# A change to a kernel

A Trainium2 kernel in Tile for eight cores. Each change is traced through the code before it is run; then its result is given, and at the end why.

## The reference

~~~python
import numpy as np
import jax
import jax.numpy as jnp
def _softmax(x, axis=-1):
    return jax.nn.softmax(x, axis=axis)
def _gelu(x):
    return jax.nn.gelu(x, approximate=True)
def _silu(x):
    return jax.nn.silu(x)
def _sigmoid(x):
    return jax.nn.sigmoid(x)
def _layernorm(x, axis=-1, eps=1e-05):
    m = jnp.mean(x, axis=axis, keepdims=True)
    v = jnp.var(x, axis=axis, keepdims=True)
    return (x - m) / jnp.sqrt(v + eps)
def _scatter_add(tgt, idx, src, axis=0):
    return tgt.at[idx].add(src)
def _segment_sum(src, seg, n):
    return jax.ops.segment_sum(src, seg, n)
kernel_name = 'mk_seq_preln_d1_jaxref_r8_57d99f'
def setup_float32(seed: int=0):
    np.random.seed(seed)
    _w = jnp.asarray
    def _L0_attn_setup():
        import jax, jax.numpy as jnp
        import numpy as np
        D = 128
        HEAD_DIM = 64
        NHEADS = D // HEAD_DIM
        def _attention(x, wq_w, wq_b, wk_w, wk_b, wv_w, wv_b, wo_w, wo_b):
            B, S, _ = x.shape
            q = x @ wq_w.T + wq_b
            k = x @ wk_w.T + wk_b
            v = x @ wv_w.T + wv_b
            q = q.reshape(B, S, NHEADS, HEAD_DIM).transpose(0, 2, 1, 3)
            k = k.reshape(B, S, NHEADS, HEAD_DIM).transpose(0, 2, 1, 3)
            v = v.reshape(B, S, NHEADS, HEAD_DIM).transpose(0, 2, 1, 3)
            scale = jnp.sqrt(jnp.asarray(HEAD_DIM, dtype=x.dtype))
            logits = jnp.einsum('bhik,bhjk->bhij', q, k) / scale
            A = jax.nn.softmax(logits, axis=-1)
            preout = jnp.einsum('bhij,bhjd->bhid', A, v)
            preout = preout.transpose(0, 2, 1, 3).reshape(B, S, D)
            return preout @ wo_w.T + wo_b
        key = jax.random.key(0)
        ks = jax.random.split(key, 9)
        B, S = (4, 256)
        scale = 1.0 / np.sqrt(D)
        inp = {'x': jax.random.normal(ks[0], (B, S, D), dtype=jnp.float32)}
        names = ['wq', 'wk', 'wv', 'wo']
        for i, n in enumerate(names):
            inp[n + '_w'] = jax.random.normal(ks[1 + 2 * i], (D, D), dtype=jnp.float32) * scale
            inp[n + '_b'] = jax.random.normal(ks[2 + 2 * i], (D,), dtype=jnp.float32) * scale
        return inp
    _L0_attn_in = _L0_attn_setup()
    def _L0_ffn_setup():
        import jax, jax.numpy as jnp
        import numpy as np
        BLOCK = 16
        _GRID = jnp.array([0.0, 0.5, 1.0, 1.5, 2.0, 3.0, 4.0, 6.0], dtype=jnp.float32)
        _MID = jnp.array([0.25, 0.75, 1.25, 1.75, 2.5, 3.5, 5.0], dtype=jnp.float32)
        def fp4_quant_dequant(x):
            shape = x.shape
            xb = x.reshape(shape[:-1] + (shape[-1] // BLOCK, BLOCK))
            scale = jnp.max(jnp.abs(xb), axis=-1, keepdims=True) / 6.0
            scale = jnp.maximum(scale, jnp.float32(1e-12))
            xn = xb / scale
            idx = jnp.searchsorted(_MID, jnp.abs(xn))
            q = _GRID[idx] * jnp.sign(xn) * scale
            return q.reshape(shape)
        def fp4_linear(x, w):
            xq = fp4_quant_dequant(x)
            wq = fp4_quant_dequant(w)
            return jnp.einsum('bsk,nk->bsn', xq, wq)
        key = jax.random.key(0)
        k1, k2, k3, k4 = jax.random.split(key, 4)
        H, I = (128, 352)
        x = jax.random.normal(k1, (4, 512, H), dtype=jnp.float32)
        w_gate = jax.random.normal(k2, (I, H), dtype=jnp.float32) * 0.02
        w_up = jax.random.normal(k3, (I, H), dtype=jnp.float32) * 0.02
        w_down = jax.random.normal(k4, (H, I), dtype=jnp.float32) * 0.02
        return {'x': x, 'w_gate': w_gate, 'w_up': w_up, 'w_down': w_down}
    _L0_ffn_in = _L0_ffn_setup()
    _d = {'L0_attn_x': _L0_attn_in['x'], 'L0_attn_wq_w': _L0_attn_in['wq_w'], 'L0_attn_wq_b': _L0_attn_in['wq_b'], 'L0_attn_wk_w': _L0_attn_in['wk_w'], 'L0_attn_wk_b': _L0_attn_in['wk_b'], 'L0_attn_wv_w': _L0_attn_in['wv_w'], 'L0_attn_wv_b': _L0_attn_in['wv_b'], 'L0_attn_wo_w': _L0_attn_in['wo_w'], 'L0_attn_wo_b': _L0_attn_in['wo_b'], 'L0_ffn_w_gate': _L0_ffn_in['w_gate'], 'L0_ffn_w_up': _L0_ffn_in['w_up'], 'L0_ffn_w_down': _L0_ffn_in['w_down']}
    _x0 = _d['L0_attn_x']
    _d['L0_attn_x'] = jax.random.normal(jax.random.fold_in(jax.random.key(0), 1), (16, 512, 128), dtype=_x0.dtype)
    del _x0
    return _d
def reference_float32(L0_attn_x, L0_attn_wq_w, L0_attn_wq_b, L0_attn_wk_w, L0_attn_wk_b, L0_attn_wv_w, L0_attn_wv_b, L0_attn_wo_w, L0_attn_wo_b, L0_ffn_w_gate, L0_ffn_w_up, L0_ffn_w_down):
    def _L0_attn_ref(x, wq_w, wq_b, wk_w, wk_b, wv_w, wv_b, wo_w, wo_b):
        import jax, jax.numpy as jnp
        import numpy as np
        D = 128
        HEAD_DIM = 64
        NHEADS = D // HEAD_DIM
        def _attention(x, wq_w, wq_b, wk_w, wk_b, wv_w, wv_b, wo_w, wo_b):
            B, S, _ = x.shape
            q = x @ wq_w.T + wq_b
            k = x @ wk_w.T + wk_b
            v = x @ wv_w.T + wv_b
            q = q.reshape(B, S, NHEADS, HEAD_DIM).transpose(0, 2, 1, 3)
            k = k.reshape(B, S, NHEADS, HEAD_DIM).transpose(0, 2, 1, 3)
            v = v.reshape(B, S, NHEADS, HEAD_DIM).transpose(0, 2, 1, 3)
            scale = jnp.sqrt(jnp.asarray(HEAD_DIM, dtype=x.dtype))
            logits = jnp.einsum('bhik,bhjk->bhij', q, k) / scale
            A = jax.nn.softmax(logits, axis=-1)
            preout = jnp.einsum('bhij,bhjd->bhid', A, v)
            preout = preout.transpose(0, 2, 1, 3).reshape(B, S, D)
            return preout @ wo_w.T + wo_b
        return _attention(x, wq_w, wq_b, wk_w, wk_b, wv_w, wv_b, wo_w, wo_b)
    def _L0_ffn_ref(x, w_gate, w_up, w_down):
        import jax, jax.numpy as jnp
        import numpy as np
        BLOCK = 16
        _GRID = jnp.array([0.0, 0.5, 1.0, 1.5, 2.0, 3.0, 4.0, 6.0], dtype=jnp.float32)
        _MID = jnp.array([0.25, 0.75, 1.25, 1.75, 2.5, 3.5, 5.0], dtype=jnp.float32)
        def fp4_quant_dequant(x):
            shape = x.shape
            xb = x.reshape(shape[:-1] + (shape[-1] // BLOCK, BLOCK))
            scale = jnp.max(jnp.abs(xb), axis=-1, keepdims=True) / 6.0
            scale = jnp.maximum(scale, jnp.float32(1e-12))
            xn = xb / scale
            idx = jnp.searchsorted(_MID, jnp.abs(xn))
            q = _GRID[idx] * jnp.sign(xn) * scale
            return q.reshape(shape)
        def fp4_linear(x, w):
            xq = fp4_quant_dequant(x)
            wq = fp4_quant_dequant(w)
            return jnp.einsum('bsk,nk->bsn', xq, wq)
        gate = fp4_linear(x, w_gate)
        y = fp4_linear(x, w_up)
        h = jax.nn.silu(gate) * y
        return fp4_linear(h, w_down)
    x = L0_attn_x
    x = x + _L0_attn_ref(_layernorm(x, axis=-1), L0_attn_wq_w, L0_attn_wq_b, L0_attn_wk_w, L0_attn_wk_b, L0_attn_wv_w, L0_attn_wv_b, L0_attn_wo_w, L0_attn_wo_b)
    x = x + _L0_ffn_ref(_layernorm(x, axis=-1), L0_ffn_w_gate, L0_ffn_w_up, L0_ffn_w_down)
    return x
_drawn_inputs = setup_float32
def setup_float32(seed=0):
    import zlib
    import numpy as np
    out = dict(_drawn_inputs(seed))
    spreads = {}
    factors = {'L0_attn_wq_b': 5.414,
     'L0_attn_wk_b': 8.0,
     'L0_ffn_w_gate': 5.815,
     'L0_ffn_w_up': 5.686,
     'L0_ffn_w_down': 5.723}
    for name, (base, spread) in spreads.items():
        noise = np.random.default_rng([zlib.crc32(name.encode()), seed]).standard_normal(out[name].shape)
        drawn = base * np.exp(spread * noise) if base else spread * noise
        out[name] = jnp.asarray(drawn.astype(out[name].dtype))
    for name, factor in factors.items():
        out[name] = (out[name] * factor).astype(out[name].dtype)
    return out
def setup_inputs():
    return {k: jnp.asarray(v).astype(jnp.bfloat16) for k, v in setup_float32(0).items()}
def reference(**inputs):
    out = reference_float32(**{k: v.astype(jnp.float32) for k, v in inputs.items()})
    return jax.tree.map(lambda v: v.astype(jnp.bfloat16), out)
~~~

## The kernel

This version passes the check below.

~~~python
import concourse.tile as tile
import concourse.bass as bass
from concourse import mybir
F32, F16, BF16 = mybir.dt.float32, mybir.dt.float16, mybir.dt.bfloat16
A = mybir.AluOpType
AF = mybir.ActivationFunctionType
AX = mybir.AxisListType
CORES = ("core_a", "core_b", "hbm")
ONE_DOWN = 1.0 - 2.0**-12
ONES16 = 0.007826805114746094
def input_shard_spec():
    return {
        "L0_attn_x": (CORES, None, None),
        "L0_ffn_w_gate": (CORES, None),
        "L0_ffn_w_up": (CORES, None),
        "L0_ffn_w_down": (("core_a", "core_b"), "hbm"),
    }
def kernel(tc, ins, outs):
    nc = tc.nc
    x_in = ins["L0_attn_x"]
    out = outs[0]
    V, S, G, T = nc.vector, nc.scalar, nc.gpsimd, nc.tensor
    from contextlib import ExitStack
    ctx = ExitStack()
    with ctx:
        cst = ctx.enter_context(tc.sbuf_pool(name="cst", bufs=1))
        wk = ctx.enter_context(tc.sbuf_pool(name="wk", bufs=3))
        ps = ctx.enter_context(tc.psum_pool(name="ps", bufs=2))
        ps1 = ctx.enter_context(tc.psum_pool(name="ps1", bufs=1))
        def pt(tag, shape, dt, name):
            return (ps1 if tag in ("m", "t") else ps).tile(shape, dt, name=name, tag=tag)
        x_sb = cst.tile([128, 2, 4, 128], BF16, name="x_sb")
        w_sb = {n: cst.tile([128, 128], BF16, name=n + "_sb") for n in ("wq", "wk", "wv", "wo")}
        bq = cst.tile([128, 1], BF16, name="bq")
        bk = cst.tile([128, 1], BF16, name="bk")
        bo = cst.tile([128, 1], BF16, name="bo")
        bv = cst.tile([128, 1], BF16, name="bv")
        wf = cst.tile([128, 176], BF16, name="wf")
        V.memset(wf[:], 0.0)
        def load_x(b, eng):
            eng.dma_start(out=x_sb[:, b], in_=x_in[b].rearrange("(p t) f -> p t f", t=4))
        def load_b(t, n, eng):
            with nc.allow_non_contiguous_dma(reason="small bias"):
                eng.dma_start(out=t[:], in_=ins[f"L0_attn_{n}_b"][:].rearrange("(d o) -> d o", o=1))
        load_x(0, nc.sync)
        load_x(1, nc.scalar)
        for n, e in (("wq", nc.sync), ("wk", nc.scalar), ("wv", nc.sync), ("wo", nc.scalar)):
            e.dma_start(out=w_sb[n][:], in_=ins[f"L0_attn_{n}_w"][:, :])
        load_b(bq, "wq", nc.sync)
        load_b(bk, "wk", nc.scalar)
        nc.sync.dma_start(out=wf[0:44, 0:128], in_=ins["L0_ffn_w_gate"][:, :])
        nc.scalar.dma_start(out=wf[44:88, 0:128], in_=ins["L0_ffn_w_up"][:, :])
        nc.sync.dma_start(out=wf[96:128, :], in_=ins["L0_ffn_w_down"][:, :])
        load_b(bv, "wv", nc.sync)
        load_b(bo, "wo", nc.sync)
        idb = cst.tile([128, 128], BF16, name="idb")
        idh = cst.tile([128, 128], F16, name="idh")
        cen = cst.tile([128, 128], BF16, name="cen")
        mhalf = cst.tile([128, 8], F32, name="mhalf")
        qT = cst.tile([128, 2, 2, 512], F16, name="qT")
        kT = cst.tile([128, 2, 2, 512], F16, name="kT")
        va = cst.tile([128, 2, 4, 2, 65], F16, name="va")
        mcz = cst.tile([128, 4, 4, 128], F16, name="mcz")
        hq = cst.tile([128, 8, 384], BF16, name="hq")
        wfq = cst.tile([128, 192], F16, name="wfq")
        def late_consts():
            G.memset(va[:, :, :, :, 64:65], 1.0)
            G.memset(wfq[:, 176:192], 0.0)
            G.memset(cen[:], -1.0 / 128)
            G.affine_select(out=cen[:], in_=cen[:], compare_op=A.not_equal, fill=127.0 / 128, base=0, pattern=[[-1, 128]], channel_multiplier=1)
            G.memset(hq[:].rearrange("p i (c j) -> p i c j", c=2)[:, :, :, 176:192], 0.0)
        bqs = cst.tile([128, 1], F32, name="bqs")
        bkf = cst.tile([128, 1], F32, name="bkf")
        bvf = cst.tile([128, 1], F32, name="bvf")
        bob = cst.tile([128, 128], BF16, name="bob")
        xn = cst.tile([128, 2, 4, 128], F16, name="xn")
        st = cst.tile([128, 8, 6], F32, name="st")
        mv = cst.tile([128, 8, 2], F32, name="mv")
        rs1 = cst.tile([128, 8], F32, name="rs1")
        def ln_stats(b):
            for t in range(4):
                i = b * 4 + t
                V.bn_stats(out=st[:, i, :], in_=x_sb[:, b, t, :])
            if b == 0:
                V.tensor_copy(out=idh[:], in_=idb[:])
            for t in range(4):
                i = b * 4 + t
                V.bn_aggr(out=mv[:, i, :], in_=st[:, i, :])
            sl = slice(b * 4, b * 4 + 4)
            V.tensor_scalar(out=rs1[:, sl], in0=mv[:, sl, 1], scalar1=1e-5, scalar2=None, op0=A.add)
            G.tensor_tensor(out=rs1[:, sl], in0=rs1[:, sl], in1=mhalf[:, sl], op=A.pow)
        def ln_norm(b):
            for t in range(4):
                i = b * 4 + t
                V.tensor_scalar(out=xn[:, b, t, :], in0=x_sb[:, b, t, :], scalar1=mv[:, i, 0:1], scalar2=rs1[:, i:i + 1],
                                op0=A.subtract, op1=A.mult)
        wT = {}
        def w_trans(n):
            p = pt("t", [128, 128], BF16, "p_wt")
            T.transpose(p[:], w_sb[n][:], idb[:])
            wT[n] = cst.tile([128, 128], BF16, name=n + "T")
            S.copy(out=wT[n][:], in_=p[:])
        xT = cst.tile([128, 2, 512], BF16, name="xT")
        xnT = cst.tile([128, 2, 512], F16, name="xnT")
        def x_trans(b):
            p = pt("t", [128, 4, 128], BF16, "p_xT")
            for t in range(4):
                T.transpose(p[:, t, :], x_sb[:, b, t, :], idb[:])
            V.tensor_copy(out=xT[:, b, :], in_=p[:].rearrange("p t f -> p (t f)"))
        def xn_trans(b):
            p = pt("m", [128, 4, 128], F16, "p_xnT")
            for t in range(4):
                T.transpose(p[:, t, :], xn[:, b, t, :], idh[:])
            V.tensor_copy(out=xnT[:, b, :], in_=p[:].rearrange("p t f -> p (t f)"))
        def qk(b):
            pq = pt("X", [128, 512], F32, "p_q")
            T.matmul(pq[:], lhsT=wT["wq"][:], rhs=xnT[:, b, :], start=True, stop=True)
            pk = pt("X", [128, 512], F32, "p_k")
            T.matmul(pk[:], lhsT=wT["wk"][:], rhs=xnT[:, b, :], start=True, stop=True)
            for h in range(2):
                hs = slice(h * 64, h * 64 + 64)
                if b == 0 and h == 0:
                    V.tensor_scalar(out=kT[0:64, b, h, :], in0=pk[hs, :], scalar1=bkf[hs, :], scalar2=None, op0=A.add)
                S.activation(out=qT[0:64, b, h, :], in_=pq[hs, :], func=AF.Identity, scale=0.125, bias=bqs[hs, :])
                if b == 1 or h == 1:
                    S.activation(out=kT[0:64, b, h, :], in_=pk[hs, :], func=AF.Identity, bias=bkf[hs, :])
        def vproj(b):
            pv = pt("o", [128, 4, 2, 64], F32, "p_v")
            for t in range(4):
                T.matmul(pv[:, t].rearrange("p h d -> p (h d)"), lhsT=xnT[:, b, t * 128:(t + 1) * 128], rhs=wT["wv"][:], start=True, stop=True)
            S.copy(out=va[:, b, :, :, 0:64], in_=pv[:])
        on = cst.tile([128, 2, 4, 128], F16, name="on")
        exs = {}
        state = {}
        def att_max(u, steps=range(4)):
            b, h = divmod(u, 2)
            for t in steps:
                pl = pt("L", [128, 512], F32, "pl")
                T.matmul(pl[:], lhsT=qT[:, b, h, t * 128:(t + 1) * 128], rhs=kT[:, b, h, :], start=True, stop=True)
                V.tensor_reduce(out=mcz[:, u, t, 64:65], in_=pl[:], axis=AX.X, op=A.max, negate=True)
        def att_row(u):
            b, h = divmod(u, 2)
            pr = pt("m", [128, 512], F16, "p_mr")
            for t in range(4):
                T.transpose(pr[:, t * 128:(t + 1) * 128], mcz[:, u, t, :], idh[:])
            V.tensor_copy(out=qT[64:65, b, h, :], in_=pr[64:65, :])
        def att_exp(u, steps=range(4)):
            b, h = divmod(u, 2)
            if u not in exs:
                exs[u] = wk.tile([128, 4, 512], F16, name="ex")
            ex = exs[u]
            for t in steps:
                pe = pt("X", [128, 512], F32, "pe")
                T.matmul(pe[:], lhsT=kT[:, b, h, t * 128:(t + 1) * 128], rhs=qT[:, b, h, :], start=True, stop=True)
                state["exp"] = S.activation(out=ex[:, t, :], in_=pe[:], func=AF.Exp)
        def att_out(u):
            b, h = divmod(u, 2)
            ex = exs[u]
            po = pt("o", [128, 4, 65], F32, "p_o")
            for t in range(4):
                for j in range(4):
                    T.matmul(po[:, t, :], lhsT=ex[:, j, t * 128:(t + 1) * 128], rhs=va[:, b, j, h, :], start=(j == 0), stop=(j == 3))
            ri = wk.tile([128, 4, 1], F32, name="ri")
            V.reciprocal(out=ri[:], in_=po[:, :, 64:65])
            V.tensor_tensor(out=on[:, b, :, h * 64:h * 64 + 64], in0=po[:, :, 0:64], in1=ri[:].broadcast_to([128, 4, 64]), op=A.mult)
        wr = cst.tile([128, 8, 184], F16, name="wr")
        wsend = cst.tile([128, 184], F16, name="wsend")
        wdC = cst.tile([128, 4, 32], F16, name="wdC")
        def quant_w():
            v = wf[:].rearrange("p (b k) -> p b k", k=16)
            am = wk.tile([128, 11, 1], F32, name="amw")
            V.tensor_reduce(out=am[:, :, 0], in_=v, axis=AX.X, op=A.max, apply_absolute_value=True)
            s = wk.tile([128, 11, 1], F32, name="sw")
            V.tensor_scalar(out=s[:], in0=am[:], scalar1=1.0 / 6, scalar2=1e-12, op0=A.mult, op1=A.max)
            iv = wk.tile([128, 11, 1], F32, name="ivw")
            V.reciprocal(out=iv[:], in_=s[:])
            xv = wk.tile([128, 176], F32, name="xvw")
            V.scalar_tensor_tensor(out=xv[:].rearrange("p (b k) -> p b k", k=16), in0=v, scalar=ONE_DOWN,
                                   in1=iv[:].broadcast_to([128, 11, 16]), op0=A.mult, op1=A.mult)
            fp4_round(xv[:], 176, s[:].broadcast_to([128, 11, 16]), wfq[:, 0:176].rearrange("p (b k) -> p b k", k=16), "w")
            p = pt("t", [128, 3, 128], F16, "p_w")
            T.transpose(p[:, 0, :], wfq[:, 0:128], idh[:])
            T.transpose(p[0:64, 1, :], wfq[:, 128:192], idh[:])
            T.transpose(p[64:128, 1, :], wfq[:, 0:64], idh[:])
            T.transpose(p[:, 2, :], wfq[:, 64:192], idh[:])
            V.tensor_copy(out=wsend[:, 0:88], in_=p[:, 0, 0:88])
            V.tensor_copy(out=wsend[:, 88:184].rearrange("p (a n) -> p a n", a=3), in_=p[:, :, 96:128])
        def send_w():
            with tc.collective(replica_groups=[list(range(8))], shared_outs=[wr[:]], sems=1) as cc:
                (recv,) = cc.sems
                inc = cc.remote_dma_broadcast_einops(wr[:], wsend[:], remote_sem=recv, repeat="R p f -> S p R f")
                cc.wait_inc(recv, 16, acquire=[wr[:]])
            G.tensor_copy(out=wdC[0:64], in_=wr[0:64, 0::2, 120:152])
            G.tensor_copy(out=wdC[64:128], in_=wr[64:128, 1::2, 120:152])
        def fp4_round(xnv, n, s_b, dst, tag):
            E = wk.tile([128, n], BF16, name="E" + tag)
            S.activation(out=E[:], in_=xnv, func=AF.Abs, scale=512.0)
            V.tensor_scalar(out=E[:], in0=E[:], scalar1=640.0, scalar2=None, op0=A.max)
            t = wk.tile([128, n], F16, name="t" + tag)
            V.tensor_tensor(out=t[:], in0=xnv, in1=E[:], op=A.add)
            q = wk.tile([128, n], BF16, name="q" + tag)
            V.tensor_tensor(out=q[:], in0=t[:], in1=E[:], op=A.subtract)
            G.tensor_tensor(out=dst, in0=q[:].rearrange("p (b k) -> p b k", k=16), in1=s_b, op=A.mult)
        onT = cst.tile([128, 2, 512], F16, name="onT")
        xqT = cst.tile([128, 2, 512], F16, name="xqT")
        woh = cst.tile([128, 128], F16, name="woh")
        wol = cst.tile([128, 128], F16, name="wol")
        y = cst.tile([128, 2, 4, 128], BF16, name="y")
        NOSYNC = mybir.DependencyInfo(mybir.DependencyClass.NoSync, mybir.DependencyReason.DATA)
        rs2s = {}
        def wo_center():
            p = pt("t", [128, 128], F32, "p_woc")
            T.matmul(p[:], lhsT=w_sb["wo"][:], rhs=cen[:], start=True, stop=True)
            S.copy(out=woh[:], in_=p[:])
            V.tensor_tensor(out=wol[:], in0=p[:], in1=woh[:], op=A.subtract)
        def ln2(b):
            p = pt("t", [128, 4, 128], F16, "p_onT")
            for t in range(4):
                T.transpose(p[:, t, :], on[:, b, t, :], idh[:])
            S.activation(out=onT[:, b, :], in_=p[:].rearrange("p t f -> p (t f)"), func=AF.Identity, bias=bvf[:])
            px = pt("o", [128, 4, 128], F32, "p_x1")
            for t in range(4):
                ts_ = slice(t * 128, (t + 1) * 128)
                T.matmul(px[:, t, :], lhsT=xT[:, b, ts_], rhs=cen[:], start=True, stop=False)
                T.matmul(px[:, t, :], lhsT=bob[:], rhs=cen[:], start=False, stop=False)
                T.matmul(px[:, t, :], lhsT=onT[:, b, ts_], rhs=wol[:], start=False, stop=False)
                T.matmul(px[:, t, :], lhsT=onT[:, b, ts_], rhs=woh[:], start=False, stop=True)
            xc = wk.tile([128, 4, 128], F32, name="xc")
            S.copy(out=xc[:], in_=px[:])
            ss = wk.tile([128, 4], F32, name="ss")
            junk = wk.tile([128, 128], F16, name="junk")
            for t in range(4):
                S.activation(out=junk[:], in_=px[:, t, :], func=AF.Square, accum_out=ss[:, t:t + 1])
            va2 = wk.tile([128, 4], F32, name="va2")
            G.tensor_scalar(out=va2[:], in0=ss[:], scalar1=1.0 / 128, scalar2=1e-5, op0=A.mult, op1=A.add)
            rs2 = wk.tile([128, 4], F32, name="rs2")
            rs2s[b] = rs2
            G.tensor_tensor(out=rs2[:], in0=va2[:], in1=mhalf[:, 0:4], op=A.pow)
            am = wk.tile([128, 4, 8], F32, name="amx")
            V.tensor_reduce(out=am[:], in_=xc[:].rearrange("p t (b k) -> p t b k", k=16), axis=AX.X, op=A.max, apply_absolute_value=True)
            sd = wk.tile([128, 4, 1], F32, name="sd")
            V.scalar_tensor_tensor(out=sd[:, :, 0], in0=va2[:], scalar=1e-12, in1=rs2[:], op0=A.mult, op1=A.mult)
            s = wk.tile([128, 4, 8], F32, name="sx")
            V.scalar_tensor_tensor(out=s[:], in0=am[:], scalar=1.0 / 6, in1=sd[:].broadcast_to([128, 4, 8]), op0=A.mult, op1=A.max)
            iv = wk.tile([128, 32, 1], F32, name="ivx")
            s32 = s[:].rearrange("p t (b o) -> p (t b) o", o=1)
            V.reciprocal(out=iv[:], in_=s32)
            xv = wk.tile([128, 512], F32, name="xvx")
            V.tensor_tensor(out=xv[:].rearrange("p (b k) -> p b k", k=16), in0=xc[:].rearrange("p t (b k) -> p (t b) k", k=16),
                            in1=iv[:].broadcast_to([128, 32, 16]), op=A.mult)
            xq = wk.tile([128, 4, 128], F16, name="xq")
            fp4_round(xv[:], 512, s32.broadcast_to([128, 32, 16]), xq[:].rearrange("p t (b k) -> p (t b) k", k=16), "x")
            p = pt("t", [128, 4, 128], F16, "p_xqT")
            for t in range(4):
                T.transpose(p[:, t, :], xq[:, t, :], idh[:])
            V.tensor_copy(out=xqT[:, b, :], in_=p[:].rearrange("p t f -> p (t f)"))
        def ffn_up(b, ts, xeng=G, qeng=G):
            n = len(ts)
            hh = wk.tile([128, 704], F32, name="hh")
            for u, t in enumerate(ts):
                lt = xqT[:, b, t * 128:(t + 1) * 128]
                pg = pt("L", [128, 352], F32, "pg")
                T.matmul(pg[:], lhsT=lt, rhs=wr[:, :, 0:44], start=True, stop=True)
                pu = pt("X", [128, 352], F32, "pu")
                T.matmul(pu[:], lhsT=lt, rhs=wr[:, :, 44:88], start=True, stop=True)
                sg = wk.tile([128, 352], F32, name="sg")
                si = S.activation(out=sg[:], in_=pg[:], func=AF.Silu, scale=rs2s[b][:, t:t + 1])
                tc.add_manual_dep(si.ins, state["exp"].ins.name, NOSYNC, reason="exp before silu")
                V.scalar_tensor_tensor(out=hh[:, u * 352:(u + 1) * 352], in0=pu[:], scalar=rs2s[b][:, t:t + 1], in1=sg[:], op0=A.mult, op1=A.mult)
            N = 352 * n
            hv = hh[:, 0:N].rearrange("p (b k) -> p b k", k=16)
            am = wk.tile([128, 44, 1], F32, name="amh")
            V.tensor_reduce(out=am[:, 0:22 * n, 0], in_=hv, axis=AX.X, op=A.max, apply_absolute_value=True)
            s = wk.tile([128, 44, 1], F32, name="sh")
            V.tensor_scalar(out=s[:, 0:22 * n], in0=am[:, 0:22 * n], scalar1=1.0 / 6, scalar2=1e-12, op0=A.mult, op1=A.max)
            iv = wk.tile([128, 44, 1], F32, name="ivh")
            V.reciprocal(out=iv[:, 0:22 * n], in_=s[:, 0:22 * n])
            xv = wk.tile([128, 704], F32, name="xvh")
            xeng.tensor_tensor(out=xv[:, 0:N].rearrange("p (b k) -> p b k", k=16), in0=hv, in1=iv[:, 0:22 * n].broadcast_to([128, 22 * n, 16]), op=A.mult)
            E = wk.tile([128, 704], BF16, name="Eh")
            S.activation(out=E[:, 0:N], in_=xv[:, 0:N], func=AF.Abs, scale=512.0)
            V.tensor_scalar(out=E[:, 0:N], in0=E[:, 0:N], scalar1=640.0, scalar2=None, op0=A.max)
            tt = wk.tile([128, 704], F16, name="th")
            V.tensor_tensor(out=tt[:, 0:N], in0=xv[:, 0:N], in1=E[:, 0:N], op=A.add)
            q = wk.tile([128, 704], BF16, name="qh")
            V.tensor_tensor(out=q[:, 0:N], in0=tt[:, 0:N], in1=E[:, 0:N], op=A.subtract)
            for u, t in enumerate(ts):
                qeng.tensor_tensor(out=hq[:, b * 4 + t].rearrange("p (c j) -> p c j", c=2)[:, :, 0:176].rearrange("p c (b k) -> p c b k", k=16),
                                in0=q[:, u * 352:(u + 1) * 352].rearrange("p (c b k) -> p c b k", c=2, k=16),
                                in1=s[:, u * 22:(u + 1) * 22, :].rearrange("p (c b) o -> p c b o", c=2).broadcast_to([128, 2, 11, 16]), op=A.mult)
        def ffn_down(b, ts):
            for t in ts:
                hrow = hq[:, b * 4 + t]
                ph = pt("mt"[t % 2], [128, 3, 128], BF16, "p_hT")
                for c in range(3):
                    T.transpose(ph[:, c, :], hrow[:, c * 128:(c + 1) * 128], idb[:])
                hT = wk.tile([128, 3, 128], BF16, name="hT")
                S.copy(out=hT[:], in_=ph[:])
                py = pt("o", [128, 128], F32, "p_y")
                T.matmul(py[:], lhsT=idb[:], rhs=x_sb[:, b, t, :], start=True, stop=False)
                T.matmul(py[:], lhsT=bob[:], rhs=idb[:], start=False, stop=False)
                T.matmul(py[:], lhsT=onT[:, b, t * 128:(t + 1) * 128], rhs=wT["wo"][:], start=False, stop=False)
                T.matmul(py[:], lhsT=hT[:, 0, :], rhs=wr[:, 0::2, 88:120], start=False, stop=False)
                T.matmul(py[:], lhsT=hT[:, 1, :], rhs=wdC[:].rearrange("p a n -> p (a n)"), start=False, stop=False)
                T.matmul(py[:], lhsT=hT[:, 2, :], rhs=wr[:, 1::2, 152:184], start=False, stop=True)
                S.copy(out=y[:, b, t, :], in_=py[:])
        E_ = mybir.EngineType
        with tc.manual_schedule(engines={E_.DVE, E_.Activation, E_.Pool, E_.PE}):
            V.memset(mhalf[:], -0.5)
            V.memset(qT[64:128].rearrange("p a b f -> p (a b f)").bitcast(F32), 0.0)
            G.memset(idb[:], 0.0)
            G.memset(kT[64:128].rearrange("p a b f -> p (a b f)").bitcast(F32), 0.0)
            G.affine_select(out=idb[:], in_=idb[:], compare_op=A.not_equal, fill=1.0, base=0, pattern=[[-1, 128]], channel_multiplier=1)
            V.memset(mcz[:].rearrange("p a b f -> p (a b f)").bitcast(F32), 0.0)
            G.memset(kT[64:65].rearrange("p a b f -> p (a b f)").bitcast(F32), ONES16)
            ln_stats(0)
            w_trans("wq")
            w_trans("wk")
            ln_stats(1)
            ln_norm(0)
            xn_trans(0)
            V.tensor_scalar(out=bqs[:], in0=bq[:], scalar1=0.125, scalar2=None, op0=A.mult)
            V.tensor_copy(out=bkf[:], in_=bk[:])
            qk(0)
            ln_norm(1)
            w_trans("wv")
            att_max(0, (0, 1))
            xn_trans(1)
            att_max(0, (2, 3))
            qk(1)
            late_consts()
            vproj(0)
            att_max(1, (0,))
            att_row(0)
            att_max(1, (1,))
            att_exp(0, (0,))
            att_max(1, (2,))
            att_exp(0, (1,))
            quant_w()
            att_exp(0, (2,))
            att_max(1, (3,))
            att_exp(0, (3,))
            x_trans(0)
            w_trans("wo")
            att_max(2, (0,))
            att_row(1)
            send_w()
            att_exp(1, (0,))
            att_max(2, (1,))
            att_exp(1, (1,))
            V.tensor_copy(out=bvf[:], in_=bv[:])
            V.tensor_copy(out=bob[:], in_=bo[:].broadcast_to([128, 128]))
            att_out(0)
            att_exp(1, (2,))
            wo_center()
            att_max(2, (2,))
            att_exp(1, (3,))
            att_max(2, (3,))
        att_out(1)
        ln2(0)
        att_row(2)
        att_exp(2)
        vproj(1)
        x_trans(1)
        att_max(3)
        att_row(3)
        att_exp(3)
        att_out(2)
        att_out(3)
        pieces = [(0, (0, 1)), (0, (2, 3)), (1, (0, 1)), (1, (2, 3))]
        ya = [cst.tile([128, 8, 128 * len(ts)], BF16, name=f"ya{i}") for i, (b, ts) in enumerate(pieces)]
        with tc.collective(replica_groups=[list(range(8))], shared_outs=[t[:] for t in ya], sems=len(pieces)) as cc:
            recvs = cc.sems
            def gather(i):
                b, ts = pieces[i]
                cc.remote_dma_broadcast_einops(ya[i][:], y[:, b, ts[0]:ts[-1] + 1, :].rearrange("p t f -> p (t f)"), remote_sem=recvs[i], repeat="R p f -> S p R f")
            ffn_up(0, (0, 1))
            ln2(1)
            ffn_up(0, (2, 3))
            ffn_down(0, (0, 1))
            gather(0)
            ffn_up(1, (0, 1))
            ffn_down(0, (2, 3))
            gather(1)
            ffn_up(1, (2,), V, V)
            ffn_down(1, (0, 1))
            gather(2)
            ffn_up(1, (3,), V, V)
            ffn_down(1, (2,))
            ffn_down(1, (3,))
            gather(3)
            for i, (b, ts) in enumerate(pieces):
                cc.wait_inc(recvs[i], 16, acquire=[ya[i][:]])
        ov = out[:, :, :].rearrange("(r b) (p t) f -> b p r t f", b=2, t=4)
        for i, (b, ts) in enumerate(pieces):
            nc.sync.dma_start(out=ov[b][:, :, ts[0]:ts[-1] + 1, :].rearrange("p r t f -> p r (t f)"), in_=ya[i][:])
~~~

## The check

Each version is built for the chip and then run in the instruction-level simulator with its race detector on. The run must end, and the outputs must be finite and agree with the reference within bounds. A version can fail by a data race, a semaphore race, a deadlock, NaN or inf, wrong values, a read of memory that it has not written, or a refusal by the build. The simulator fills memory that was never written with NaN and refuses most reads of bytes that still belong to an earlier tile. Tile gives a tile its slot at its first write; tiles of one tag take their slots in the order in which the code first writes them, while other ready work may be reordered; a deadlock over slots is found when the kernel is built.

## Change 1, to the kernel above

~~~diff
--- before.py
+++ after.py
@@ -166,7 +166,8 @@
         wr = cst.tile([128, 8, 184], F16, name="wr")
         wsend = cst.tile([128, 184], F16, name="wsend")
         wdC = cst.tile([128, 4, 32], F16, name="wdC")
-        def quant_w():
+        qw = {}
+        def quant_w1():
             v = wf[:].rearrange("p (b k) -> p b k", k=16)
             am = wk.tile([128, 11, 1], F32, name="amw")
             V.tensor_reduce(out=am[:, :, 0], in_=v, axis=AX.X, op=A.max, apply_absolute_value=True)
@@ -177,7 +178,13 @@
             xv = wk.tile([128, 176], F32, name="xvw")
             V.scalar_tensor_tensor(out=xv[:].rearrange("p (b k) -> p b k", k=16), in0=v, scalar=ONE_DOWN,
                                    in1=iv[:].broadcast_to([128, 11, 16]), op0=A.mult, op1=A.mult)
-            fp4_round(xv[:], 176, s[:].broadcast_to([128, 11, 16]), wfq[:, 0:176].rearrange("p (b k) -> p b k", k=16), "w")
+            qw["s"], qw["xv"] = s, xv
+        def quant_w2():
+            qw["E"] = fp4_scale(qw["xv"][:], 176, "w")
+        def quant_w3():
+            fp4_finish(qw["xv"][:], qw["E"], 176, qw["s"][:].broadcast_to([128, 11, 16]),
+                       wfq[:, 0:176].rearrange("p (b k) -> p b k", k=16), "w", G)
+        def quant_w4():
             p = pt("t", [128, 3, 128], F16, "p_w")
             T.transpose(p[:, 0, :], wfq[:, 0:128], idh[:])
             T.transpose(p[0:64, 1, :], wfq[:, 128:192], idh[:])
@@ -192,15 +199,17 @@
                 cc.wait_inc(recv, 16, acquire=[wr[:]])
             G.tensor_copy(out=wdC[0:64], in_=wr[0:64, 0::2, 120:152])
             G.tensor_copy(out=wdC[64:128], in_=wr[64:128, 1::2, 120:152])
-        def fp4_round(xnv, n, s_b, dst, tag):
+        def fp4_scale(xnv, n, tag):
             E = wk.tile([128, n], BF16, name="E" + tag)
             S.activation(out=E[:], in_=xnv, func=AF.Abs, scale=512.0)
+            return E
+        def fp4_finish(xnv, E, n, s_b, dst, tag, eng):
             V.tensor_scalar(out=E[:], in0=E[:], scalar1=640.0, scalar2=None, op0=A.max)
             t = wk.tile([128, n], F16, name="t" + tag)
             V.tensor_tensor(out=t[:], in0=xnv, in1=E[:], op=A.add)
             q = wk.tile([128, n], BF16, name="q" + tag)
             V.tensor_tensor(out=q[:], in0=t[:], in1=E[:], op=A.subtract)
-            G.tensor_tensor(out=dst, in0=q[:].rearrange("p (b k) -> p b k", k=16), in1=s_b, op=A.mult)
+            eng.tensor_tensor(out=dst, in0=q[:].rearrange("p (b k) -> p b k", k=16), in1=s_b, op=A.mult)
         onT = cst.tile([128, 2, 512], F16, name="onT")
         xqT = cst.tile([128, 2, 512], F16, name="xqT")
         woh = cst.tile([128, 128], F16, name="woh")
@@ -249,7 +258,7 @@
             V.tensor_tensor(out=xv[:].rearrange("p (b k) -> p b k", k=16), in0=xc[:].rearrange("p t (b k) -> p (t b) k", k=16),
                             in1=iv[:].broadcast_to([128, 32, 16]), op=A.mult)
             xq = wk.tile([128, 4, 128], F16, name="xq")
-            fp4_round(xv[:], 512, s32.broadcast_to([128, 32, 16]), xq[:].rearrange("p t (b k) -> p (t b) k", k=16), "x")
+            fp4_finish(xv[:], fp4_scale(xv[:], 512, "x"), 512, s32.broadcast_to([128, 32, 16]), xq[:].rearrange("p t (b k) -> p (t b) k", k=16), "x", G)
             p = pt("t", [128, 4, 128], F16, "p_xqT")
             for t in range(4):
                 T.transpose(p[:, t, :], xq[:, t, :], idh[:])
@@ -321,48 +330,46 @@
             xn_trans(0)
             V.tensor_scalar(out=bqs[:], in0=bq[:], scalar1=0.125, scalar2=None, op0=A.mult)
             V.tensor_copy(out=bkf[:], in_=bk[:])
+            quant_w1()
             qk(0)
+            quant_w2()
+            w_trans("wv")
             ln_norm(1)
-            w_trans("wv")
+            late_consts()
+            quant_w3()
             att_max(0, (0, 1))
             xn_trans(1)
             att_max(0, (2, 3))
             qk(1)
-            late_consts()
+            quant_w4()
+            att_max(1, (0, 1))
+            att_row(0)
             vproj(0)
-            att_max(1, (0,))
-            att_row(0)
-            att_max(1, (1,))
+            att_max(1, (2,))
             att_exp(0, (0,))
-            att_max(1, (2,))
-            att_exp(0, (1,))
-            quant_w()
-            att_exp(0, (2,))
             att_max(1, (3,))
-            att_exp(0, (3,))
+            att_exp(0, (1, 2, 3))
+            send_w()
             x_trans(0)
             w_trans("wo")
-            att_max(2, (0,))
-            att_row(1)
-            send_w()
-            att_exp(1, (0,))
-            att_max(2, (1,))
-            att_exp(1, (1,))
             V.tensor_copy(out=bvf[:], in_=bv[:])
             V.tensor_copy(out=bob[:], in_=bo[:].broadcast_to([128, 128]))
-            att_out(0)
-            att_exp(1, (2,))
+            att_max(2, (0, 1))
+            att_row(1)
             wo_center()
             att_max(2, (2,))
-            att_exp(1, (3,))
+            att_exp(1, (0,))
             att_max(2, (3,))
-        att_out(1)
+            att_exp(1, (1, 2, 3))
+            att_out(0)
+            att_max(3, (0, 1))
+            att_out(1)
         ln2(0)
         att_row(2)
+        att_max(3, (2, 3))
         att_exp(2)
         vproj(1)
         x_trans(1)
-        att_max(3)
         att_row(3)
         att_exp(3)
         att_out(2)
~~~

### Trace

1. The hunks, in order.
   - `quant_w` becomes `quant_w1` to `quant_w4`, with `s`, `xv`, `E` carried in the dict `qw`. Tiles: `amw`, `sw`, `ivw`, `xvw`, `Ew`, `tw`, `qw`; PSUM tag `t` for `p_w`.
   - `fp4_round` becomes `fp4_scale` (the ScalarE Abs) and `fp4_finish` (three VectorE ops and a multiply on `eng`).
   - `ln2` calls the two halves back to back with `G`.
   - The manual block is reordered: weight quantisation starts before `qk(0)`, and `late_consts`, `w_trans("wv")`, `vproj(0)`, `send_w`, `att_max(1..3)`, `att_exp` and `att_out(0)` move. `att_out(1)` and `att_max(3, (0, 1))` enter the block.
   - After the block, `att_max(3)` becomes `att_max(3, (2, 3))`, placed before `att_exp(2)`.

2. Are the names bound before use? `quant_w2` calls `fp4_scale`, defined further down, but the call happens in the schedule, after that `def`. `qw["s"]` and `qw["xv"]` are set by `quant_w1`, called first; `qw["E"]` is set by `quant_w2` before `quant_w3`. The Python dict `qw` does not clash with a tile named `"q" + tag`. `eng` receives `G`, and its multiply has SBUF operands only (`q`, `s`, `wfq`), so GpSimd meets no PSUM. Shapes stay at 176 = 11 × 16.

3. Do the held tiles lose their slots? Each of `sw`, `xvw`, `Ew` is written once in the whole kernel, with 3 slots per tag. No later tile of the tag can claim the slot, so the longer life costs nothing and adds no space.

4. Can in-order engines deadlock in the early part? VectorE: `bqs`, `bkf`, `quant_w1`, then `kT` from `pk` in `qk(0)`, then `ln_norm(1)`. ScalarE: the `qk(0)` activations, the Abs into `Ew`, the copy of `wvT`. PE: `pq`, `pk`, transpose of `wv`. The Abs waits for `xvw`, written earlier on VectorE; `quant_w1` waits only for the `wf` memset and its loads, all issued before the block. `quant_w3`'s first VectorE op waits for that Abs, which waits on nothing later. Every wait points backwards in code order.

5. What does `quant_w4` read? `wfq[:, 128:192]` covers columns 176 to 191, zeroed in `late_consts()`. That call precedes `quant_w3` on Pool, and both precede the transposes. `wfq[:, 0:176]` comes from `quant_w3`. `idh` was written in `ln_stats(0)`. All 192 columns have a writer.

6. Tag `t` has one slot. Sequence: `wq`, `wk`, `wv`, `p_w`, `p_xT`, `wo`, `p_woc`, then `p_onT`. Each is evacuated within its own function, so each release precedes the next first write in code order. Tag `m` in the manual block: `p_xnT(0)`, `p_xnT(1)`, `p_mr(0)`, `p_mr(1)`, all evacuated in place by VectorE.

7. Tags with two slots. `X`: `qk(0)` takes both, `qk(1)` needs both freed by activations earlier on ScalarE and the one VectorE op, then the `pe` tiles alternate, each freed by its Exp. `L`: each `pl` is freed by its reduce. `o`: `pv`, `po` of unit 0, `po` of unit 1, then `px`; `pv` is freed by its copy and `po` by the multiply into `on`. Banks: 3 × 2 + 2 = 8, unchanged.

8. Could a max be taken after row 64 of `qT` is set? `att_max` contracts over all 128 partitions, and row 64 of `kT` holds ones, so `att_row(u)` must follow all four steps of `att_max(u)`. Unit 0: (0,1), (2,3), then `att_row(0)`. Unit 1: (0,1) before `att_row(0)`, then 2, then 3, with `att_row(1)` after the first two steps of unit 2. Unit 2: (0,1), 2, 3, then `att_row(2)` after `ln2(0)`. Unit 3: (0,1) in the block, (2,3) outside, then `att_row(3)`. Sixteen reduces in all, each `t` once. `qT[64:65, b, h, :]` is disjoint between units, so `att_row(0)` between unit 1's steps disturbs nothing.

9. Does every exponential follow its row? `att_exp(0, (0,))` follows `att_row(0)`; `att_exp(1, (0,))` follows `att_row(1)`; `att_exp(2)` and `att_exp(3)` follow theirs. Steps for unit 0 are 0 and (1,2,3), for unit 1 the same: all four `ex[:, t, :]` are filled.

10. `att_out(0)` reads `exs[0]`, `exs[1]` stays for `att_out(1)`, and `va[:, 0]` is filled by `vproj(0)` plus the 64:65 column of ones from `late_consts()`. `vproj(0)` needs `wT["wv"]` and `xnT[:, 0]`, both earlier. Tag `ex`: units 0, 1, 2 take three slots; unit 3 needs unit 0's, and `att_out(0)` already precedes it. No slot cycle.

11. `send_w` now follows `att_exp(0, (1, 2, 3))`. `wsend` columns 0:88 and 88:184 come from `quant_w4`, earlier. Pool then waits for 16 on `recv`; the next Pool work is in `ln2(0)`, and no Pool op that feeds a peer's send lies after the wait, so all eight cores send before they wait. `wr` is received once, and one semaphore serves one broadcast, so no second increment can meet the wait.

12. The rest of the moved reads. `bvf` and `bob` are written in the block before `ln2(0)`; `xT[:, 0]` by `x_trans(0)`; `woh`, `wol` by `wo_center` after `late_consts` wrote `cen`; `wT["wo"]` before `ffn_down`. `on[:, 0]` is complete after `att_out(1)`. `state["exp"]` at the `ffn_up` calls is the last Exp of unit 3, earlier than every Silu, so the manual edge points forward.

13. PSUM conflicts: the halves of `p_w` are written by TensorE and read by VectorE as before, and the language's tracking orders same-bank access of two engines. The Trainium skill (PSUM page) requires that guard by bank and quadrant; no moved line bypasses the tracker.

14. Weighing. No step found a fault. The riskiest change is moving `att_max(3)` and `att_max(1)` around the row writes, closed by step 8: `att_row(1)` follows `att_max(1, (3,))` and `att_row(3)` follows `att_max(3, (2, 3))`. Next is the in-order wait of VectorE on the Abs, closed by step 4. The forecast is a pass, with some doubt left to the builder's manual scheduling.

Verdict before the run: it passes the check (chance of passing: 88 in 100).

### Result

The version passed the check.

## Why change 1 passed

A near version produced NaN or inf:

~~~text
concourse.bass_interp.WorkerFailure: Worker process crashed during simulation: 1 (exit code 1), 2 (exit code 1), 3 (exit code 1), 4 (exit code 1), 5 (exit code 1), 6 (exit code 1), 7 (exit code 1), 8 (exit code 1)
Worker 1 raised bass_rust.NonfiniteError: p_w_269 has 1024 nan elements, 8.333333333333332%
(The other workers' errors are in this exception's `raised`, and on stderr.)
~~~

From that version to this one:

~~~diff
--- before.py
+++ after.py
@@ -336,4 +336,5 @@
             w_trans("wv")
             ln_norm(1)
+            late_consts()
             quant_w3()
             att_max(0, (0, 1))
@@ -342,5 +343,4 @@
             qk(1)
             quant_w4()
-            late_consts()
             att_max(1, (0, 1))
             att_row(0)
~~~

The place that the near version broke is the padding of `wfq`. `quant_w3` fills `wfq[:, 0:176]` only. `quant_w4` transposes `wfq[:, 128:192]` and `wfq[:, 64:192]`, so it also reads columns 176 to 191. Their only writer is `G.memset(wfq[:, 176:192], 0.0)` in `late_consts()`.

This version calls `late_consts()` before `quant_w3()`, so the write precedes the transposes. Tile orders conflicting accesses as the code states them. A memset written after a read is only a later write and cannot supply that read. In the starting kernel `late_consts()` likewise preceded `quant_w()`.

The near version called `late_consts()` after `quant_w4()`. The transposes then read bytes that nothing had written, which the simulator fills with NaN. The message names `p_w_269`, with 1024 NaN elements at 8.33 %, so 12288 in all. It does not name the transpose. Likely the read is the VectorE copy of `p[:, :, 96:128]` into `wsend`: 128 partitions of 3 × 32 F16 give 12288. The 16 unwritten columns become 16 rows of 32 elements in `p[:, 1, 96:128]` and 16 more in `p[:, 2, 96:128]`, which is 1024.

The deciding rule, that unwritten memory is NaN, comes from the check's text. The message agrees with it.

On a chip. No chip run of this version is shown, and a pass in the simulator leaves that open.

The trace in hindsight. The forecast was right. Step 5 decided it: it found columns 176 to 191 and their writer ahead of the transposes. Step 14 nevertheless ranked the `att_max` moves as riskiest.

Step 3 is false in "Each of `sw`, `xvw`, `Ew` is written once": `Ew` is written twice, by the Abs and by the in-place `V.tensor_scalar` with 640.0. Its slot argument still holds.

Step 11 is false in "no Pool op that feeds a peer's send lies after the wait": the Pool operations of `ln2(0)` lie after it and feed `y`, which `gather(0)` sends. Only the feeders of `wsend` all precede it. `cc.wait_inc` itself holds no engine; Pool waits at the `wdC` copies, which read `wr`.

The pass settles step 14's doubt about the manual schedule.

To carry over. When a change moves a set-up call such as `late_consts()` or an early stage such as the weight quantisation, list every column that the moved readers touch, padding included, and check that its writer still comes first in the code.
